# Second-layer attention: the key-head expansion on the Vector engine and its handshake with the score matmuls

A Trainium2 kernel in raw Bass, reviewed for correctness before it was run.

## The reference

~~~python
import numpy as np
import jax
import jax.numpy as jnp
def _softmax(x, axis=-1):
    return jax.nn.softmax(x, axis=axis)
def _gelu(x):
    return jax.nn.gelu(x, approximate=True)
def _silu(x):
    return jax.nn.silu(x)
def _sigmoid(x):
    return jax.nn.sigmoid(x)
def _layernorm(x, axis=-1, eps=1e-05):
    m = jnp.mean(x, axis=axis, keepdims=True)
    v = jnp.var(x, axis=axis, keepdims=True)
    return (x - m) / jnp.sqrt(v + eps)
def _scatter_add(tgt, idx, src, axis=0):
    return tgt.at[idx].add(src)
def _segment_sum(src, seg, n):
    return jax.ops.segment_sum(src, seg, n)
kernel_name = 'mk_vit_tower_cls_d2_tok_img768_r4_fc6875'
def setup_inputs(seed: int=0):
    np.random.seed(seed)
    _w = jnp.asarray
    def _rec_inputs():
        import jax
        import jax.numpy as jnp
        _rk = jax.random.key(seed)
        x = -0.000125008 + 0.999885 * jax.random.normal(jax.random.fold_in(_rk, 1), (8, 1, 256, 256), jnp.float32)
        cls_tok = 0.02 * jax.random.normal(jax.random.fold_in(_rk, 5), (1, 1, 192), jnp.float32)
        return (x, cls_tok)
    x, cls_tok = _rec_inputs()
    def _L0_tok_setup():
        import jax, jax.numpy as jnp
        import numpy as np
        C, H, W = (1, 256, 256)
        P = 32
        D_TOK = 192
        B = 32
        D_PATCH = C * P * P
        def _patchify(x):
            Bx = x.shape[0]
            x = x.reshape(Bx, C, H // P, P, W // P, P)
            x = x.transpose(0, 2, 4, 1, 3, 5)
            return x.reshape(Bx, H // P * (W // P), D_PATCH)
        key = jax.random.key(seed)
        k_x, k_w, k_b = jax.random.split(key, 3)
        x = jax.random.normal(k_x, (B, C, H, W), dtype=jnp.float32)
        bound = 1.0 / np.sqrt(D_PATCH)
        w = jax.random.uniform(k_w, (D_TOK, D_PATCH), jnp.float32, -bound, bound)
        b = jax.random.uniform(k_b, (D_TOK,), jnp.float32, -bound, bound)
        return {'x': x, 'w': w, 'b': b}
    _L0_tok_all = _L0_tok_setup()
    _L0_tok_in = {k: v for k, v in _L0_tok_all.items() if k in ('w', 'b')}
    del _L0_tok_all
    def _L0_attn_setup():
        import jax, jax.numpy as jnp
        import numpy as np
        B, S, D = (2, 1024, 192)
        key = jax.random.key(seed)
        kx, kq, kk, kv, ko = jax.random.split(key, 5)
        x = jax.random.normal(kx, (B, S, D), dtype=jnp.float32)
        Wq = 0.01 * jax.random.normal(kq, (D, D), dtype=jnp.float32)
        Wk = 0.01 * jax.random.normal(kk, (D, D), dtype=jnp.float32)
        Wv = 0.01 * jax.random.normal(kv, (D, D), dtype=jnp.float32)
        Wo = 0.01 * jax.random.normal(ko, (D, D), dtype=jnp.float32)
        return {'x': x, 'Wq': Wq, 'Wk': Wk, 'Wv': Wv, 'Wo': Wo}
    _L0_attn_all = _L0_attn_setup()
    _L0_attn_in = {k: v for k, v in _L0_attn_all.items() if k in ('Wq', 'Wk', 'Wv', 'Wo')}
    del _L0_attn_all
    def _L0_ffn_setup():
        import jax, jax.numpy as jnp
        import numpy as np
        B, T, C = (2, 256, 192)
        H, NE, K = (768, 8, 2)
        key = jax.random.key(seed)
        k1, k2, k3, k4 = jax.random.split(key, 4)
        x = jax.random.normal(k1, (B, T, C), dtype=jnp.float32)
        w_fc = jax.random.normal(k2, (C, H * NE), dtype=jnp.float32) * 0.02
        w_proj = jax.random.normal(k3, (H * NE, C), dtype=jnp.float32) * (0.02 * (2 * 12) ** (-0.5))
        w_gate = jax.random.normal(k4, (C, NE), dtype=jnp.float32) * 0.02
        return {'x': x, 'w_fc': w_fc, 'w_proj': w_proj, 'w_gate': w_gate}
    _L0_ffn_all = _L0_ffn_setup()
    _L0_ffn_in = {k: v for k, v in _L0_ffn_all.items() if k in ('w_fc', 'w_proj', 'w_gate')}
    del _L0_ffn_all
    def _L1_attn_setup():
        import jax, jax.numpy as jnp
        import numpy as np
        NUM_HEADS = 12
        ACT_BITS = 8
        W_BITS = 8
        EXP_COEF = (0.35815147, 0.96963238, 1.0)
        LN2 = 0.6931471805599453
        N_EXP = 30
        def ste_round(x):
            return x + jax.lax.stop_gradient(jnp.round(x) - x)
        def fq_act(x, bits=ACT_BITS):
            mn = jax.lax.stop_gradient(jnp.min(x))
            mx = jax.lax.stop_gradient(jnp.max(x))
            qmax = 2.0 ** bits - 1.0
            scale = jnp.maximum((mx - mn) / qmax, 1e-08)
            zero = jnp.round(-mn / scale)
            q = jnp.clip(ste_round(x / scale) + zero, 0.0, qmax)
            return ((q - zero) * scale, scale)
        def fq_weight(w, bits=W_BITS):
            amax = jax.lax.stop_gradient(jnp.max(jnp.abs(w), axis=1, keepdims=True))
            qmax = 2.0 ** (bits - 1) - 1.0
            scale = jnp.maximum(amax / qmax, 1e-08)
            q = jnp.clip(ste_round(w / scale), -qmax - 1.0, qmax)
            return q * scale
        def int_softmax(x, scale):
            a, b, c = EXP_COEF
            x_int = ste_round(x / scale)
            x_int = x_int - jnp.max(x_int, axis=-1, keepdims=True)
            x0_int = jnp.floor(-LN2 / scale)
            x_int = jnp.maximum(x_int, N_EXP * x0_int)
            qexp = jnp.floor(x_int / x0_int)
            r = x_int - x0_int * qexp
            b_int = jnp.floor(b / a / scale)
            c_int = jnp.floor(c / a / (scale * scale))
            p_int = r * (r + b_int) + c_int
            e = p_int * jnp.exp2(-qexp) * (a * scale * scale)
            return e / jnp.sum(e, axis=-1, keepdims=True)
        key = jax.random.key(seed)
        ks = jax.random.split(key, 5)
        B, N, C = (64, 197, 192)
        x = jax.random.normal(ks[0], (B, N, C), dtype=jnp.float32)
        w_qkv = jax.random.normal(ks[1], (3 * C, C), dtype=jnp.float32) * 0.02
        b_qkv = jax.random.normal(ks[2], (3 * C,), dtype=jnp.float32) * 0.02
        w_proj = jax.random.normal(ks[3], (C, C), dtype=jnp.float32) * 0.02
        b_proj = jax.random.normal(ks[4], (C,), dtype=jnp.float32) * 0.02
        return {'x': x, 'w_qkv': w_qkv, 'b_qkv': b_qkv, 'w_proj': w_proj, 'b_proj': b_proj}
    _L1_attn_all = _L1_attn_setup()
    _L1_attn_in = {k: v for k, v in _L1_attn_all.items() if k in ('w_qkv', 'b_qkv', 'w_proj', 'b_proj')}
    del _L1_attn_all
    def _L1_ffn_setup():
        import jax, jax.numpy as jnp
        import numpy as np
        N_EMBD = 192
        EXPERT_SIZES = [(8, 128), (8, 256)]
        TOP_K = 8
        NORM_TOPK_PROB = True
        EXPERT_WIDTHS = []
        for cnt, w in EXPERT_SIZES:
            EXPERT_WIDTHS += [w] * cnt
        EXPERT_OFFSETS = np.concatenate([[0], np.cumsum(EXPERT_WIDTHS)]).astype(np.int64)
        NUM_EXPERTS = len(EXPERT_WIDTHS)
        TOTAL_WIDTH = int(EXPERT_OFFSETS[-1])
        key = jax.random.key(seed)
        k1, k2, k3, k4 = jax.random.split(key, 4)
        x = jax.random.normal(k1, (1, 512, N_EMBD), dtype=jnp.float32)
        router_w = jax.random.normal(k2, (NUM_EXPERTS, N_EMBD), dtype=jnp.float32) * 0.02
        w1 = jnp.clip(jax.random.normal(k3, (N_EMBD, TOTAL_WIDTH), dtype=jnp.float32) * 0.02, -0.06, 0.06)
        w2 = jnp.clip(jax.random.normal(k4, (TOTAL_WIDTH, N_EMBD), dtype=jnp.float32) * 0.02, -0.06, 0.06)
        return {'x': x, 'router_w': router_w, 'w1': w1, 'w2': w2}
    _L1_ffn_all = _L1_ffn_setup()
    _L1_ffn_in = {k: v for k, v in _L1_ffn_all.items() if k in ('router_w', 'w1', 'w2')}
    del _L1_ffn_all
    return {'x': x, 'cls_tok': cls_tok, 'L0_tok_w': _L0_tok_in['w'], 'L0_tok_b': _L0_tok_in['b'], 'L0_attn_Wq': _L0_attn_in['Wq'], 'L0_attn_Wk': _L0_attn_in['Wk'], 'L0_attn_Wv': _L0_attn_in['Wv'], 'L0_attn_Wo': _L0_attn_in['Wo'], 'L0_ffn_w_fc': _L0_ffn_in['w_fc'], 'L0_ffn_w_proj': _L0_ffn_in['w_proj'], 'L0_ffn_w_gate': _L0_ffn_in['w_gate'], 'L1_attn_w_qkv': _L1_attn_in['w_qkv'], 'L1_attn_b_qkv': _L1_attn_in['b_qkv'], 'L1_attn_w_proj': _L1_attn_in['w_proj'], 'L1_attn_b_proj': _L1_attn_in['b_proj'], 'L1_ffn_router_w': _L1_ffn_in['router_w'], 'L1_ffn_w1': _L1_ffn_in['w1'], 'L1_ffn_w2': _L1_ffn_in['w2']}
def reference(x, cls_tok, L0_tok_w, L0_tok_b, L0_attn_Wq, L0_attn_Wk, L0_attn_Wv, L0_attn_Wo, L0_ffn_w_fc, L0_ffn_w_proj, L0_ffn_w_gate, L1_attn_w_qkv, L1_attn_b_qkv, L1_attn_w_proj, L1_attn_b_proj, L1_ffn_router_w, L1_ffn_w1, L1_ffn_w2):
    import jax
    import jax.numpy as jnp
    def _L0_tok_ref(x, w, b):
        import jax, jax.numpy as jnp
        import numpy as np
        C, H, W = (1, 256, 256)
        P = 32
        D_TOK = 192
        B = 32
        D_PATCH = C * P * P
        def _patchify(x):
            Bx = x.shape[0]
            x = x.reshape(Bx, C, H // P, P, W // P, P)
            x = x.transpose(0, 2, 4, 1, 3, 5)
            return x.reshape(Bx, H // P * (W // P), D_PATCH)
        patches = _patchify(x)
        return jnp.einsum('bld,td->blt', patches, w) + b
    def _L0_attn_ref(x, Wq, Wk, Wv, Wo):
        import jax, jax.numpy as jnp
        import numpy as np
        B, S, D = (2, 1024, 192)
        q = jnp.einsum('bsd,ed->bse', x, Wq) * 0.1
        k = jnp.einsum('bsd,ed->bse', x, Wk) * 0.1
        v = jnp.einsum('bsd,ed->bse', x, Wv)
        attn = jnp.einsum('bqd,bkd->bqk', q, k) * 0.1
        attn = attn * attn + attn
        attn_out = jnp.einsum('bqk,bkd->bqd', attn, v)
        out = jnp.einsum('bsd,ed->bse', attn_out, Wo) * 0.1
        return out
    def _L0_ffn_ref(x, w_fc, w_proj, w_gate):
        import jax, jax.numpy as jnp
        import numpy as np
        B, T, C = (2, 256, 192)
        H, NE, K = (768, 8, 2)
        router_logits = jnp.einsum('btc,ce->bte', x, w_gate)
        router_probs = jax.nn.softmax(router_logits, axis=-1)
        top_p, top_i = jax.lax.top_k(router_probs, K)
        top_p = top_p / jnp.sum(top_p, axis=-1, keepdims=True)
        wf = w_fc.reshape(C, H, NE)
        h_all = jnp.einsum('btc,che->bthe', x, wf)
        h = jnp.take_along_axis(h_all, top_i[:, :, None, :], axis=-1)
        h = jax.nn.gelu(h, approximate=True)
        wp = w_proj.reshape(H, C, NE)
        o_all = jnp.einsum('bthk,hce->btcke', h, wp)
        o = jnp.take_along_axis(o_all, top_i[:, :, None, :, None], axis=-1)[..., 0]
        o = jnp.einsum('btck,btk->btc', o, top_p)
        return o
    def _L1_attn_ref(x, w_qkv, b_qkv, w_proj, b_proj):
        import jax, jax.numpy as jnp
        import numpy as np
        NUM_HEADS = 12
        ACT_BITS = 8
        W_BITS = 8
        EXP_COEF = (0.35815147, 0.96963238, 1.0)
        LN2 = 0.6931471805599453
        N_EXP = 30
        def ste_round(x):
            return x + jax.lax.stop_gradient(jnp.round(x) - x)
        def fq_act(x, bits=ACT_BITS):
            mn = jax.lax.stop_gradient(jnp.min(x))
            mx = jax.lax.stop_gradient(jnp.max(x))
            qmax = 2.0 ** bits - 1.0
            scale = jnp.maximum((mx - mn) / qmax, 1e-08)
            zero = jnp.round(-mn / scale)
            q = jnp.clip(ste_round(x / scale) + zero, 0.0, qmax)
            return ((q - zero) * scale, scale)
        def fq_weight(w, bits=W_BITS):
            amax = jax.lax.stop_gradient(jnp.max(jnp.abs(w), axis=1, keepdims=True))
            qmax = 2.0 ** (bits - 1) - 1.0
            scale = jnp.maximum(amax / qmax, 1e-08)
            q = jnp.clip(ste_round(w / scale), -qmax - 1.0, qmax)
            return q * scale
        def int_softmax(x, scale):
            a, b, c = EXP_COEF
            x_int = ste_round(x / scale)
            x_int = x_int - jnp.max(x_int, axis=-1, keepdims=True)
            x0_int = jnp.floor(-LN2 / scale)
            x_int = jnp.maximum(x_int, N_EXP * x0_int)
            qexp = jnp.floor(x_int / x0_int)
            r = x_int - x0_int * qexp
            b_int = jnp.floor(b / a / scale)
            c_int = jnp.floor(c / a / (scale * scale))
            p_int = r * (r + b_int) + c_int
            e = p_int * jnp.exp2(-qexp) * (a * scale * scale)
            return e / jnp.sum(e, axis=-1, keepdims=True)
        B, N, C = x.shape
        H = NUM_HEADS
        D = C // H
        attn_scale = D ** (-0.5)
        qkv = jnp.einsum('bnc,oc->bno', x, fq_weight(w_qkv)) + b_qkv
        qkv, _ = fq_act(qkv)
        q, _ = fq_act(qkv[:, :, :C])
        k, _ = fq_act(qkv[:, :, C:2 * C])
        v, _ = fq_act(qkv[:, :, 2 * C:])
        q = q.reshape(B, N, H, D).transpose(0, 2, 1, 3)
        k = k.reshape(B, N, H, D).transpose(0, 2, 1, 3)
        v = v.reshape(B, N, H, D).transpose(0, 2, 1, 3)
        attn = jnp.einsum('bhnd,bhmd->bhnm', q, k) * attn_scale
        attn, kv_scale = fq_act(attn)
        attn = int_softmax(attn, kv_scale)
        out = jnp.einsum('bhnm,bhmd->bhnd', attn, v)
        out = out.transpose(0, 2, 1, 3).reshape(B, N, C)
        out, _ = fq_act(out)
        out = jnp.einsum('bnc,oc->bno', out, fq_weight(w_proj)) + b_proj
        out, _ = fq_act(out)
        return out
    def _L1_ffn_ref(x, router_w, w1, w2):
        import jax, jax.numpy as jnp
        import numpy as np
        N_EMBD = 192
        EXPERT_SIZES = [(8, 128), (8, 256)]
        TOP_K = 8
        NORM_TOPK_PROB = True
        EXPERT_WIDTHS = []
        for cnt, w in EXPERT_SIZES:
            EXPERT_WIDTHS += [w] * cnt
        EXPERT_OFFSETS = np.concatenate([[0], np.cumsum(EXPERT_WIDTHS)]).astype(np.int64)
        NUM_EXPERTS = len(EXPERT_WIDTHS)
        TOTAL_WIDTH = int(EXPERT_OFFSETS[-1])
        B, S, D = x.shape
        xt = x.reshape(-1, D)
        T = xt.shape[0]
        logits = jnp.einsum('td,ed->te', xt, router_w)
        probs = jax.nn.softmax(logits, axis=-1)
        topk_w, topk_idx = jax.lax.top_k(probs, TOP_K)
        if NORM_TOPK_PROB:
            topk_w = topk_w / jnp.sum(topk_w, axis=-1, keepdims=True)
        comb = jnp.zeros((T, NUM_EXPERTS), dtype=xt.dtype)
        comb = comb.at[jnp.arange(T)[:, None], topk_idx].add(topk_w)
        out = jnp.zeros_like(xt)
        for e in range(NUM_EXPERTS):
            off = int(EXPERT_OFFSETS[e])
            wd = EXPERT_WIDTHS[e]
            h = jax.nn.gelu(xt @ w1[:, off:off + wd])
            out = out + comb[:, e:e + 1] * (h @ w2[off:off + wd, :])
        return out.reshape(B, S, D)
    h = _L0_tok_ref(x, L0_tok_w, L0_tok_b)
    h = jnp.concatenate([jnp.broadcast_to(cls_tok, (h.shape[0], 1, h.shape[2])), h], axis=1)
    h = h + _L0_attn_ref(_layernorm(h, axis=-1), L0_attn_Wq, L0_attn_Wk, L0_attn_Wv, L0_attn_Wo)
    h = h + _L0_ffn_ref(_layernorm(h, axis=-1), L0_ffn_w_fc, L0_ffn_w_proj, L0_ffn_w_gate)
    h = h + _L1_attn_ref(_layernorm(h, axis=-1), L1_attn_w_qkv, L1_attn_b_qkv, L1_attn_w_proj, L1_attn_b_proj)
    h = h + _L1_ffn_ref(_layernorm(h, axis=-1), L1_ffn_router_w, L1_ffn_w1, L1_ffn_w2)
    return h
_drawn_inputs = setup_inputs
def setup_inputs(seed=0):
    import zlib
    import numpy as np
    out = dict(_drawn_inputs(seed))
    spreads = {}
    factors = {'cls_tok': 8.0,
     'L0_attn_Wq': 8.0,
     'L0_attn_Wk': 8.0,
     'L0_attn_Wv': 8.0,
     'L0_attn_Wo': 8.0,
     'L0_ffn_w_fc': 2.765,
     'L0_ffn_w_proj': 2.701,
     'L0_ffn_w_gate': 3.117,
     'L1_attn_w_qkv': 3.241,
     'L1_attn_b_qkv': 6.027,
     'L1_attn_w_proj': 2.896,
     'L1_ffn_router_w': 3.134}
    for name, (base, spread) in spreads.items():
        noise = np.random.default_rng([zlib.crc32(name.encode()), seed]).standard_normal(out[name].shape)
        drawn = base * np.exp(spread * noise) if base else spread * noise
        out[name] = jnp.asarray(drawn.astype(out[name].dtype))
    for name, factor in factors.items():
        out[name] = (out[name] * factor).astype(out[name].dtype)
    return out
~~~

## The kernel before

This version deadlocked:

~~~text
DeadlockException: Deadlock detected!
simulate(): machine quiescent with 25 timeline(s) still parked — deadlock:
  core 0 I-102: parked on SemWait { wait: SyncWait { sync_type: semaphore, id: 221, ant_name: Some("pv_cls_mm"), wait_mode: sem_ge_imm, wait_value: Some(1), wait_reg: None }, receive_overhead_ns: 0 }
  core 0 I-1802: parked on SemWait { wait: SyncWait { sync_type: semaphore, id: 200, ant_name: Some("k_heads_ready"), wait_mode: sem_ge_imm, wait_value: Some(1), wait_reg: None }, receive_overhead_ns: 12 }
  core 0 I-185: parked on SemWait { wait: SyncWait { sync_type: semaphore, id: 203, ant_name: Some("v_raw_ready"), wait_mode: sem_ge_imm, wait_value: Some(2), wait_reg: None }, receive_overhead_ns: 8 }
  core 0 I-3267: parked on SemWait { wait: SyncWait { sync_type: semaphore, id: 208, ant_name: Some("sc_mm"), wait_mode: sem_ge_imm, wait_value: Some(2), wait_reg: None }, receive_overhead_ns: 8 }
  core 0 I-3269: parked on DeviceAcquire { device: Engine { engine: Activation, component: WAIT_STAGE }, role: OTHER, parts: DeviceParts { mask: 65535, mode: 0 } }
  core 0 I-3271: parked on DeviceAcquire { device: Engine { engine: Activation, component: WAIT_STAGE }, role: OTHER, parts: DeviceParts { mask: 65535, mode: 0 } }
  core 0 I-3273: parked on DeviceAcquire { device: Engine { engine: Activation, component: WAIT_STAGE }, role: OTHER, parts: DeviceParts { mask: 65535, mode: 0 } }
[cut]
~~~

Parts that the change does not touch are left out, as marked.

~~~python
from contextlib import ExitStack
import concourse.bass as bass
from concourse import mybir
F32 = mybir.dt.float32
BF16 = mybir.dt.bfloat16
F32R = mybir.dt.float32r
I32 = mybir.dt.int32
ALU = mybir.AluOpType
ACT = mybir.ActivationFunctionType
X = mybir.AxisListType.X
XY = mybir.AxisListType.XY
B, D, PATCH = 8, 192, 64
S = PATCH + 1
KC, DC = 2, 96
DM = 2 * (D - 128)
NT = 5
HALF = 4 * S
NH, HD, HC = 12, 16, 6
TOKK = 8
EPS = 1e-5
HT = 128
MAGIC = 12582912.0
QMAX, SMIN = 255.0, 1e-8
# ... lines 24 to 26 left out
ROWS = 50
OFFSET = 192.0
LR = 38
SLOT = 32
def build(nc, t):
    with ExitStack() as ctx:
        def sb(name, shape, dt=F32):
            return ctx.enter_context(nc.sbuf_tensor(name, shape, dt))
        def sem(name):
            return ctx.enter_context(nc.semaphore(name))
        PB = [ctx.enter_context(nc.psum_tensor(f"bank{i}", [128, 512], F32)) for i in range(8)]
        class Area:
            def __init__(self, name, words):
                self.raw, self.at, self.words = sb(name, [128, words]), 0, words
            def take(self, p, shape):
# ... lines 42 to 46 left out
                self.at += n
                names = "abcd"[:len(shape)]
                return flat.rearrange(f"p ({' '.join(names)}) -> p {' '.join(names)}", **dict(zip(names[1:], shape[1:])))
            def again(self):
# ... lines 51 to 62 left out
        ident_bf = sb("ident_bf", [128, 128], BF16)
        head_mask = sb("head_mask", [DC, HC])
        cls_mask = sb("cls_mask", [DC, KC, SLOT])
        h = sb("h", [128, NT, D])
# ... lines 67 to 108 left out
        comb_dram = [nc.dram_tensor(f"comb{y}_dram", (n, B * S), F32).ap() for y, n in enumerate((E0, E1))]
# ... lines 110 to 121 left out
        qkv = attn1_area.take(DC, [6, B, S])
        qkv_int = sb("qkv_int", [DC, 6, B, S], BF16)
        k_heads = attn1_area.take(DC, [6, B * S]).rearrange("p a b -> p (a b)").bitcast(BF16).rearrange(
            "p (j b h s) -> p j b h s", j=KC, b=B, h=HC)
        q_cls = sb("q_cls", [DC, KC, B, SLOT], BF16)
        last_mask = sb("last_mask", [LR, NH])
# ... lines 128 to 136 left out
        quot = hidden_area.take(128, [ROWS, S // 2 + 1]).rearrange("p r s -> p (r s)").bitcast(BF16)[:, 0:ROWS * S].rearrange(
            "p (r s) -> p r s", s=S)
        e_t = attn1_area.take(128, [4 * HC, 128])
        e_cls = attn1_area.take(S, [2, 128])
        v_raw = attn1_area.take(LR, [B, HC, HD])
        v_last = attn1_area.take(LR, [4, NH, 2, HD + 1])
        e_last = hidden_area.take(LR, [4, 128])
# ... lines 144 to 259 left out
        q_cls_ready = sem("q_cls_ready")
        k_heads_ready = sem("k_heads_ready")
        v1_ones = sem("v1_ones")
        v_zero = sem("v_zero")
# ... lines 264 to 308 left out
        CHUNKS = [(0, 14), (14, 26), (26, 38), (38, 50)]
        TURN_BANKS = [(1, 2), (3, 0), (1, 2), (3, 0)]
        ET_ACT = [4, 8, 11, 14]
        ET_DVE = [0, 0, 1, 2]
        PAIR_COLS = NH * 2 * (HD + 1)
        SUMS = [2, 3, 4, 5]
        PAIRS = [(0, 1), (6, 7)]
        MADE = (1, 2)
# ... lines 317 to 322 left out
        LOAD_TILES = [T0] * E0 + [4] * 6
        LOADS = len(LOAD_TILES)
        TILES = [[Tile(0, x // T0, x // T0, x % T0 == 0, x // T0, x % T0) for x in range(E0 * T0)],
                 [Tile(1, 8 + x // 2, x // 2, x % 2 == 0, E0 + x // 4, x % 4) for x in range(16)]
                 + [Tile(1, x - 16, x - 8, True, E0 + x // 4, x % 4) for x in range(16, 24)]]
        ENTRIES = []
        for tiles in TILES:
            order = [("h", 0), ("h", 1), ("w", 0)]
            for x in range(2, len(tiles)):
                order += [("w", tiles[x].turn)] * (tiles[x].first and tiles[x].made) + [("h", x)]
            ENTRIES.append(order)
# ... lines 334 to 344 left out
        K_HEADS_ACT = (4, 5)
        block = ctx.enter_context(nc.Block())
        @block.sync
        def _(sp):
# ... lines 349 to 368 left out
            def load1(n):
                sp.wait_ge(w_lo_done[n % 2], 4 * ((E0 + n) // 2))
                if n == 1:
                    sp.wait_ge(pv_cls_mm, 1)
                    sp.wait_ge(e_ready, len(CHUNKS))
                load(n % 2, t["fc1"][(n + 2) % 6], t["pj1"][(n + 2) % 6], 4)
            load0(2)
# ... lines 376 to 398 left out
        def _(pool):
            pool.dma_start(tok_bias[:], t["tok_bias"].partition_broadcast(128)).then_inc(bias_in, 16)
            pool.dma_start(h[0:B, 4, :], t["cls_tok"].partition_broadcast(B)).then_inc(bias_in, 16)
            pool.dma_start(ident[:], t["ident"]).then_inc(consts_in, 16)
            pool.dma_start(head_mask[:], t["head_mask"]).then_inc(consts_in, 16)
            pool.dma_start(cls_mask[:], t["cls_mask"]).then_inc(consts_in, 16)
            pool.dma_start(last_mask[:], t["last_mask"]).then_inc(consts_in, 16)
# ... lines 406 to 426 left out
            for i in range(4):
                for b in range(2):
                    for q in range(2):
                        pool.tensor_tensor(v_last[:, i, q::2, b, 0:HD], v_raw[:, 2 * i + b], own[:, q::2].broadcast_to([LR, HC, HD]),
                                           ALU.mult).then_inc(v_last_ready, 1)
                pool.tensor_scalar(v_last[:, i, :, :, HD], own.broadcast_to([LR, NH, 2]), 1.0, 0.0, ALU.mult,
# ... lines 433 to 441 left out
        def _(pe):
# ... lines 443 to 495 left out
            def ffn(y, n_exp):
# ... lines 497 to 536 left out
                entry("w", 0)
                for x in range(len(tiles)):
                    if x + 2 < len(tiles):
                        for e in entries_of(y, x + 2):
                            entry(*e)
# ... lines 542 to 588 left out
                if b % 4 == 3:
                    last.then_inc(s0_mm, 1)
            pe.wait_ge(v0_ready, 4)
            for n in range(2):
                pe.wait_ge(a0_ready, n + 1)
                for j in range(KC):
                    bank = PB[(6, 0)[n] + j]
                    for b in range(4 * n, 4 * n + 4):
                        last = pe.matmul(bank[0:DC, (b % 4) * S:(b % 4 + 1) * S], v0[:, b, j * DC:(j + 1) * DC],
                                         a0[:, b, :], start=True, stop=True)
                    last.then_inc(o0_mm, 1)
            pe.wait_ge(wint_ready, 1)
            turn_weights(0)
            pe.wait_ge(o0_ready, 5)
            o0_cols = o0.rearrange("p j b s -> p j (b s)")
            for i in range(NT):
                lhs = o0_cols[:, :, 2 * S * i + 1:2 * S * i + 129] if i < 4 else o0_cls
                last = mm_kc(PB[(6, 7, 0)[i // 2]][0:rows(i), (i % 2) * D:(i % 2 + 1) * D],
                             lambda kc: lhs[:, kc, :], lambda kc: w_l0[:, 3, kc, :])
                if i % 2 or i == 4:
                    last.then_inc(y0_mm, 1)
            turn_weights(1)
            fill(14, 1)
            pe.wait_ge(wint_t_ready, 6)
            transpose_x(1)
            gate(1, w_gate0, E0)
            wait_split_x(1)
            ffn(0, E0)
            turn_back(0)
            fill(34)
            transpose_x(2)
            fill(16)
            wait_split_x(2)
            for j in range(6):
                for n in range(2):
                    g = 2 * j + n
                    if g >= 8:
                        pe.wait_ge(qkv_ready, g - 7)
                    for kc in range(KC):
                        for part, x in enumerate((xt_hi, xt_lo)):
                            mm = pe.matmul(PB[g % 8][0:DC, 0:HALF], w_qkv_t[:, kc, j * DC:(j + 1) * DC],
                                           x[0:DC, kc, n * HALF:(n + 1) * HALF], start=kc + part == 0, stop=kc + part == 2)
                    mm.then_inc(qkv_mm, 1)
            statistics(0, stat_q[:].rearrange("p a j -> p (a j)"), 12, DC)
            def turn_v():
                own = [ident_bf[0:DC, 0:DC].rearrange("p (h q d) -> p h q d", q=2, d=HD)[:, :, q] for q in range(2)]
                pe.wait_ge(v_int_ready, 1)
                pe.wait_ge(ident_ready, 1)
                for n in range(2):
                    for what in range(3):
                        bank = PB[2 * what + n]
                        for b in range(4 * n, 4 * n + 4):
                            for kc in range(KC):
                                v = qkv_int[:, 4 + kc, b, :]
                                if what == 0:
                                    at = (b % 4) * D + kc * DC
                                    last = pe.transpose(bank[:, :].bitcast(BF16)[0:S, at:at + DC], v, ident_bf[0:DC, 0:DC])
                                else:
                                    even, odd = ((v[:, 1:S], v[:, 0:S - 1]),
                                                 (v[:, 0:1].broadcast_to([DC, 32]), v[:, S - 1:S].broadcast_to([DC, HC])))[what - 1]
                                    at, m, z = ((b % 4) * KC + kc) * (DC // 2), (64, 32)[what - 1], (128, LR)[what - 1]
                                    pe.matmul(bank[0:m, at:at + DC // 2], even, own[0], start=True, stop=True)
                                    last = pe.matmul(bank[m:z, at:at + DC // 2], odd, own[1], start=True, stop=True)
                        last.then_inc(v1_mm, 1)
            pe.wait_ge(q_cls_ready, 1)
            for b in range(B):
                lo = SLOT * (b % 4)
                last = mm_kc(PB[1][lo:lo + SLOT, (b // 4) * S:(b // 4 + 1) * S], lambda kc: q_cls[:, kc, b, :],
                             lambda kc: qkv_int[:, 2 + kc, b, :])
            last.then_inc(sc_mm, 1)
            pe.wait_ge(k_heads_ready, 1)
            pe.wait_ge(k_heads_act, len(K_HEADS_ACT))
            for i in range(4):
                for kc in range(KC):
                    g = 2 * i + kc
                    if g >= 6:
                        pe.wait_ge(sc_ready, g - 4)
                    bank = PB[2 + g % 6]
                    for b in (2 * i, 2 * i + 1):
                        lo = (b % 2) * PATCH
                        last = pe.matmul(bank[lo:lo + PATCH, 0:HC * S], qkv_int[:, kc, b, patch_at(b):patch_at(b) + PATCH],
                                         k_heads[:, kc, b, :, :], start=True, stop=True)
                    last.then_inc(sc_mm, 1)
            turn_v()
            pe.wait_ge(sc_ready, 9)
            statistics(1, stat_s[:], 2, 128)
            def turn_rows(c):
                pe.wait_ge(e_ready, c + 1)
                if c == 0:
                    for r in range(2):
                        last = pe.transpose(PB[0][0:S, r * 128:(r + 1) * 128], sc[:, r, :], ident[:])
                    last.then_inc(et_mm, 1)
                if c == 1:
                    pe.wait_ge(e_cls_ready, 1)
                if c >= 2:
                    pe.wait_ge(et_act, ET_ACT[c - 2])
                flat = sc[:, 2 + NH * c:2 + NH * (c + 1), :].rearrange("p r s -> p (r s)")
                for g, bank in enumerate(TURN_BANKS[c]):
                    for k in ((0, 1, 2, 3), (4, 5))[g]:
                        at = (k % 4) * 128
                        last = pe.transpose(PB[bank][:, at:at + 128], flat[:, 2 * S * k + 1:2 * S * k + 129], ident[:])
                    if g:
                        for parity in range(2):
                            last = pe.matmul(PB[bank][32 * parity:32 * parity + HC, 256:384],
                                             flat[:, (2 * S - 1) * parity::2 * S], ident[:], start=True, stop=True)
                    last.then_inc(et_mm, 1)
            def times_v(i):
                pe.wait_ge(et_act, ET_ACT[i])
                if ET_DVE[i]:
                    pe.wait_ge(et_dve, ET_DVE[i])
                pe.wait_ge(v_last_ready, 5 * (i + 1))
                pe.matmul(PB[4 + i][:, 0:PAIR_COLS], e_last[:, i, :], v_last[:, i].rearrange("p h b d -> p (h b d)"),
                          start=True, stop=False, skip_group_check=True)
                for k in range(HC):
                    last = pe.matmul(PB[4 + i][:, k * 4 * (HD + 1):(k + 1) * 4 * (HD + 1)], e_t[:, HC * i + k, :],
                                     v_pairs[:, i, 2 * k:2 * k + 2, :, :].rearrange("p h b d -> p (h b d)"),
                                     start=False, stop=True, skip_group_check=True)
                last.then_inc(pv_mm, 1)
            def times_v_cls():
                for b in range(B):
                    for kc in range(KC):
                        at = (2 * b + kc) * NH
                        last = pe.matmul(PB[1][0:DC, at:at + NH], v1_flat[:, b, kc * DC:(kc + 1) * DC],
                                         e_cls[:, b // 4, SLOT * (b % 4):SLOT * (b % 4) + NH], start=True, stop=True)
                last.then_inc(pv_cls_mm, 1)
            pe.wait_ge(v1_ready, 10)
            turn_rows(0)
            turn_rows(1)
            turn_rows(2)
            times_v(0)
            turn_rows(3)
            times_v(1)
            times_v(2)
            times_v_cls()
            times_v(3)
            statistics(2, stat_o[:], 10, 128)
            pe.wait_ge(o1_ready, 1)
            for i in range(4):
                for kc in range(KC):
                    at = (i % 2) * 256 + kc * 128
                    last = pe.transpose(PB[1 + i // 2][:, :].bitcast(BF16)[0:DC, at:at + 128],
# ... lines 730 to 746 left out
        def _(act):
# ... lines 748 to 801 left out
            def ffn(y):
# ... lines 803 to 826 left out
                entry("w", 0)
                for x in range(len(tiles)):
                    if x >= 2:
                        for e in entries_of(y, x):
# ... lines 831 to 839 left out
            def sums_out(layer):
                act.wait_ge(pj_mm[layer], len(TILES[layer]))
                for c in range(KC):
                    act.activation(xt[:, c, 0:HALF], PB[SUMS[2 * c]][:, 0:HALF], ACT.Copy).then_inc(sum_act, 1)
# ... lines 844 to 893 left out
            act.wait_ge(k_int_ready, 1)
            for head in K_HEADS_ACT:
                act.activation(k_heads[:, :, :, head, :], qkv_int[:, 2:4], ACT.Copy,
                               scale=head_mask[:, head:head + 1]).then_inc(k_heads_act, 1)
            act.wait_ge(sc_mm, 1)
            act.activation(sc[:, 0:2, :], PB[1][:, 0:2 * S].rearrange("p (h s) -> p h s", s=S),
                           ACT.Copy).then_inc(sc_ready, 1)
            for g in range(8):
                act.wait_ge(sc_mm, g + 2)
                act.activation(sc[:, 2 + HC * g:2 + HC * (g + 1), :],
                               PB[2 + g % 6][:, 0:HC * S].rearrange("p (h s) -> p h s", s=S),
                               ACT.Copy).then_inc(sc_ready, 1)
            for n in range(2):
                whole = PB[n][:, :].bitcast(BF16)[0:S, 0:4 * D].rearrange("p (b h d) -> p b h d", b=4, h=NH)
                of_pairs, left_out = (PB[k][0:p, 0:2 * D].rearrange("p (b h d) -> p b h d", b=4, h=HC)
                                      for k, p in ((2 + n, 128), (4 + n, LR)))
                act.wait_ge(v1_mm, 3 * n + 1)
# ... lines 911 to 938 left out
            def turned_rows(c, g):
                act.wait_ge(et_mm, 2 + 2 * c + g)
                bank, at = PB[TURN_BANKS[c][g]], HC * c + 4 * g
                n = (4, 2)[g]
                act.activation(e_t[:, at:at + n, :], bank[:, 0:n * 128].rearrange("p (r q) -> p r q", q=128),
                               ACT.Copy).then_inc(et_act, 1)
                if g:
                    act.wait_ge(e_last_zero, 1)
                    for p in (slice(0, HC), slice(32, 32 + HC)):
                        act.activation(e_last[p, c, :], bank[p, 256:384], ACT.Copy).then_inc(et_act, 1)
            act.wait_ge(quot_bias_ready, 1)
# ... lines 950 to 986 left out
        def _(dve):
            steps = [0]
            def then(ins):
                steps[0] += 1
                ins.then_inc(dve_done, 1)
                dve.wait_ge(dve_done, steps[0])
            def settle(ins):
                steps[0] += 1
                ins.then_inc(dve_done, 1)
            def token_stats(r, i):
                settle(dve.bn_stats(bn6[0:rows(i), i, :], h[0:rows(i), i, :]))
            def layernorm(r):
                dve.wait_ge(dve_done, steps[0])
                for i in range(NT):
                    last = dve.bn_aggr(mv[0:rows(i), i, :], bn6[0:rows(i), i, :])
                    if i < NT - 1:
                        settle(last)
                dve.wait_ge(dve_done, steps[0])
                last.then_inc(mv_ready, 1)
                dve.wait_ge(mv_ready, r + 1)
                then(dve.tensor_scalar(var_eps[:], mv[:, :, 1], EPS, None, ALU.add))
                dve.wait_ge(std_ready, r + 1)
                then(dve.reciprocal(rstd[:], std[:]))
# ... lines 1010 to 1031 left out
            def route(r, n, k, out):
# ... lines 1033 to 1035 left out
                for i in range(NT):
                    settle(dve.max(logits[:, i, n:n + 8], logits[:, i, 0:n]))
                dve.wait_ge(dve_done, steps[0])
                dve.tensor_tensor(below[:, :, 0:n + 8], logits[:, :, 0:n + 8],
                                  logits[:, :, n:n + 1].broadcast_to([128, NT, n + 8]), ALU.subtract).then_inc(soft_in, 1)
# ... lines 1041 to 1046 left out
                settle(dve.tensor_reduce(rsum[:], probs[:, :, n:n + k], X, ALU.add))
                dve.wait_ge(dve_done, steps[0])
                settle(dve.reciprocal(rinv[:], rsum[:]))
                then(dve.scalar_tensor_tensor(out[:], left[:, :, 0:n], -2.0e38, probs[:, :, 0:n], ALU.is_lt, ALU.mult))
# ... lines 1051 to 1062 left out
            def ffn(y, n_exp):
                tiles = TILES[y]
                for x in range(len(tiles)):
                    tile, k = tiles[x], ENTRIES[y].index(("h", x))
                    if tile.made:
# ... lines 1068 to 1085 left out
            def add_sums(layer):
                dve.wait_ge(pj_mm[layer], len(TILES[layer]))
                for c in range(KC):
                    dve.tensor_copy(xt[:, c, HALF:2 * HALF], PB[SUMS[2 * c + 1]][:, 0:HALF]).then_inc(sum_dve, 1)
# ... lines 1090 to 1099 left out
            def statistics(r, n, p):
# ... lines 1101 to 1103 left out
                return PB[7][:, 0:n]
            def step(ins):
                steps[0] += 1
                ins.then_inc(dve_done, 1)
                return steps[0]
            def after(n):
                dve.wait_ge(dve_done, n)
            def scale_of(name, top, negmin, factor=None):
                if factor is None:
                    then(dve.tensor_scalar(col(name), top, negmin, 1.0 / QMAX, ALU.add, ALU.mult))
                    then(dve.tensor_scalar(col(name), col(name), SMIN, None, ALU.max))
                else:
                    then(dve.scalar_tensor_tensor(col(name), top, negmin, factor, ALU.add, ALU.mult))
# ... lines 1117 to 1134 left out
            for i in range(4):
                dve.wait_ge(tok_mm, i + 1)
                settle(dve.tensor_tensor(h[:, i, :], PB[i][:, 0:D], tok_bias[:], ALU.add))
                if i:
                    dve.wait_ge(dve_done, steps[0] - 1)
                    token_stats(0, i - 1)
            token_stats(0, 4)
            dve.wait_ge(dve_done, steps[0])
            token_stats(0, 3)
            layernorm(0)
            dve.wait_ge(consts_in, 80)
            dve.tensor_copy(ident_bf[:], ident[:]).then_inc(ident_ready, 1)
            dve.wait_ge(dve_done, steps[0])
            dve.wait_ge(wq_in, 32)
            then(dve.tensor_reduce(wq_amax[:], wq_raw[:], X, ALU.max, apply_absolute_value=True))
# ... lines 1150 to 1154 left out
            for j in range(KC):
                for n in range(2):
                    dve.wait_ge(k0_mm, 2 * j + n + 1)
                    dve.tensor_scalar(half(k0, j, n), PB[4 + 2 * j + n][0:DC, 0:HALF].rearrange("p (b s) -> p b s", s=S),
                                      0.1, None, ALU.mult).then_inc(k0_ready, 1)
            for piece in range(3):
                weights_lo(0, piece)
# ... lines 1162 to 1175 left out
            route(0, E0, 2, comb0)
            ffn(0, E0)
            add_sums(0)
            layernorm(2)
            split_x(2)
            for j in range(6):
                dve.wait_ge(qkv_ready, 2 * j + 2)
                settle(dve.tensor_reduce(stat_q[:, 0, j:j + 1], qkv[:, j], XY, ALU.max))
                last = dve.tensor_reduce(stat_q[:, 1, j:j + 1], qkv[:, j], XY, ALU.min, negate=True)
                if j < 5:
                    settle(last)
            dve.wait_ge(dve_done, steps[0])
            last.then_inc(stat_ready, 1)
            g_q = statistics(0, 12, DC)
            then(dve.tensor_reduce(ext[:], g_q.rearrange("p (a j) -> p a j", j=2), X, ALU.max))
            settle(dve.tensor_reduce(col("gmax"), ext[:, 0:3], X, ALU.max))
            then(dve.tensor_reduce(col("gneg"), ext[:, 3:6], X, ALU.max))
            scale_of("s1", col("gmax"), col("gneg"))
            qq, kk, v = (qkv[:, 2 * part:2 * part + 2] for part in range(3))
            s2, s2i = col("s2"), col("s2_inv")
            def scaled(x, inv):
                return step(dve.tensor_scalar(x, x, inv, MAGIC, ALU.mult, ALU.add))
            def clipped(out, x, top):
                return dve.tensor_scalar(out, x, MAGIC, top, ALU.subtract, ALU.min)
            dve.tensor_scalar(col("s1_z"), col("gneg"), col("s1_inv"), MAGIC, ALU.mult, ALU.add).then_inc(s1_ready, 1)
            exts = step(dve.tensor_scalar(ext_t[:], ext[:], col("s1_inv"), MAGIC, ALU.mult, ALU.add))
            q_scaled = scaled(qq, colp("s1_inv", DC))
            dve.wait_ge(s1_ready, 1)
            step(dve.tensor_scalar(col("s1_hi"), col("s1_z"), -1.0, MAGIC + QMAX, ALU.mult, ALU.add))
            step(dve.tensor_scalar(col("s1_lo"), col("s1_z"), MAGIC + QMAX, None, ALU.subtract))
            tops = step(dve.tensor_scalar(col("s1_step"), col("s1"), 1.0 / QMAX, None, ALU.mult))
            k_scaled = scaled(kk, colp("s1_inv", DC))
            after(tops)
            step(dve.tensor_scalar(ext_c[:, 0:3], ext_t[:, 0:3], MAGIC, col("s1_hi"), ALU.subtract, ALU.min))
            exts = step(dve.tensor_scalar(ext_c[:, 3:6], ext_t[:, 3:6], MAGIC, col("s1_lo"), ALU.subtract, ALU.max))
            q_clipped = step(clipped(qq, qq, colp("s1_hi", DC)))
            after(exts)
            ranges = step(dve.tensor_tensor(s2, ext_c[:, 0:3], ext_c[:, 3:6], ALU.add))
            after(k_scaled)
            k_clipped = step(clipped(kk, kk, colp("s1_hi", DC)))
            after(ranges)
            scales = step(dve.tensor_scalar(s2, s2, col("s1_step"), SMIN, ALU.mult, ALU.max))
            dve.wait_ge(v_act, 2)
            clipped(v, v, colp("s1_hi", DC)).then_inc(v_dve, 1)
            after(scales)
            then(dve.reciprocal(s2i, s2))
            dve.tensor_scalar(col("ratio"), s2i, col("s1"), None, ALU.mult).then_inc(s2_ready, 1)
            dve.wait_ge(s2_ready, 1)
            zeros_at = step(dve.tensor_tensor(col("s2_z"), ext_c[:, 3:6], col("ratio"), ALU.mult))
            q_scaled = scaled(qq, colp("ratio", DC, 0))
            after(zeros_at)
            zeros_at = step(dve.tensor_scalar(col("s2_z"), col("s2_z"), MAGIC, None, ALU.add))
            k_scaled = scaled(kk, colp("ratio", DC, 1))
            after(zeros_at)
            then(dve.tensor_scalar(col("s2_hi"), col("s2_z"), -1.0, MAGIC + QMAX, ALU.mult, ALU.add))
            q_int = step(clipped(qkv_int[:, 0:2], qq, colp("s2_hi", DC, 0)))
            after(k_scaled)
            clipped(qkv_int[:, 2:4], kk, colp("s2_hi", DC, 1)).then_inc(k_int_ready, 1)
            after(q_int)
            for kc in range(KC):
                q = cls_cols(qkv_int[:, kc].rearrange("p b s -> p (b s)")).unsqueeze(3).broadcast_to([DC, 4, 2, SLOT])
                own = cls_mask[:, kc, :].unsqueeze(1).unsqueeze(1).broadcast_to([DC, 4, 2, SLOT])
                last = dve.tensor_tensor(q_cls[:, kc].rearrange("p (i b) m -> p i b m", b=2), q, own, ALU.mult)
                if kc == 0:
                    settle(last)
            dve.wait_ge(dve_done, steps[0])
            last.then_inc(q_cls_ready, 1)
            dve.wait_ge(k_int_ready, 1)
            for head in range(HC):
                if head not in K_HEADS_ACT:
                    step(dve.tensor_scalar(k_heads[:, :, :, head, :], qkv_int[:, 2:4], head_mask[:, head:head + 1], None,
                                           ALU.mult))
            dve.wait_ge(v_act, 3)
            heads_done = steps[0]
            added = step(dve.tensor_scalar(v, v, MAGIC, None, ALU.add))
            after(heads_done)
            after(added)
            clipped(qkv_int[:, 4:6], v, colp("s2_hi", DC, 2)).then_inc(v_int_ready, 1)
            for g in range(9):
                a, z = (HC * g - 4, HC * g + 2) if g else (0, 2)
                dve.wait_ge(sc_ready, g + 1)
                settle(dve.tensor_reduce(row_hi[:, a:z], sc[:, a:z, :], X, ALU.max))
                settle(dve.tensor_reduce(group_lo[:, g:g + 1], sc[:, a:z, :], XY, ALU.min, negate=True))
            dve.wait_ge(dve_done, steps[0])
            then(dve.tensor_reduce(stat_s[:, 0:1], row_hi[:], X, ALU.max))
            dve.tensor_reduce(stat_s[:, 1:2], group_lo[:], X, ALU.max).then_inc(stat_ready, 1)
            then(dve.tensor_copy(g_s[:], statistics(1, 2, 128)))
            then(dve.tensor_tensor(col("qk"), c[:, columns["s2"][0]:columns["s2"][0] + 1],
                                   c[:, columns["s2"][0] + 1:columns["s2"][0] + 2], ALU.mult))
            then(dve.tensor_scalar(col("qk"), col("qk"), float(HD) ** -0.5, None, ALU.mult))
            scale_of("sa", g_s[:, 0:1], g_s[:, 1:2], col("qk"))
            dve.tensor_tensor(col("alpha"), col("qk"), col("sa_inv"), ALU.mult).then_inc(alpha_ready, 1)
            dve.wait_ge(alpha_ready, 1)
            zero_of("sa", g_s[:, 1:2], col("alpha"))
            settle(dve.tensor_scalar(col("sa_lo"), col("sa_lo"), MAGIC, None, ALU.add))
            settle(dve.tensor_scalar(col("sa_hi"), col("sa_hi"), MAGIC, None, ALU.add))
            then(dve.tensor_scalar(row_hi[:], row_hi[:], col("alpha"), MAGIC, ALU.mult, ALU.add))
            then(dve.tensor_scalar(row_hi[:], row_hi[:], col("sa_lo"), col("sa_hi"), ALU.max, ALU.min))
            exp_t, exp_r, exp_g, exp_f = (col(n) for n in ("exp_t", "exp_r", "exp_g", "exp_f"))
            then(dve.tensor_scalar(exp_t, exp_k[:], col("sa_inv"), None, ALU.mult))
            then(dve.tensor_scalar(exp_t[:, 2:3], exp_t[:, 2:3], col("sa_inv"), None, ALU.mult))
            then(dve.tensor_scalar(exp_r, exp_t, MAGIC, MAGIC, ALU.add, ALU.subtract))
            then(dve.tensor_tensor(exp_g, exp_r, exp_t, ALU.is_gt))
            then(dve.tensor_tensor(exp_f, exp_r, exp_g, ALU.subtract))
            then(dve.tensor_scalar(col("neg_x0"), exp_f[:, 0:1], -256.0, None, ALU.max))
            settle(dve.tensor_scalar(col("neg_x0_30"), col("neg_x0"), float(N_EXP), None, ALU.mult))
            then(dve.reciprocal(col("neg_inv_x0"), col("neg_x0")))
            dve.tensor_scalar(col("quot_bias"), col("neg_inv_x0"), -0.5, OFFSET - 0.5, ALU.mult,
                              ALU.add).then_inc(quot_bias_ready, 1)
            def distance(n):
                a, z = CHUNKS[n]
                s = sc[:, a:z, :]
                top = row_hi[:, a:z].unsqueeze(2).broadcast_to([128, z - a, S])
                if n < 3:
                    dve.wait_ge(t_ready, n + 1)
                else:
                    dve.wait_ge(last_t_ready, 1)
                then(dve.scalar_tensor_tensor(neg_n[:, a:z, :], s, col("sa_lo"), top, ALU.max, ALU.subtract))
                dve.tensor_scalar(neg_n[:, a:z, :], neg_n[:, a:z, :], 0.0, col("neg_x0_30"), ALU.min,
                                  ALU.max).then_inc(n_ready, 1)
            def remainder(n):
                a, z = CHUNKS[n]
                dve.wait_ge(quot_ready, n + 1)
                dve.scalar_tensor_tensor(sc[:, a:z, :], quot[:, a:z, :], col("x0"), neg_n[:, a:z, :], ALU.mult,
                                         ALU.add).then_inc(rem_ready, 1)
            def exponential(n):
                a, z = CHUNKS[n]
                dve.wait_ge(sq_ready, n + 1)
                if n < 3:
                    dve.wait_ge(pow2_ready, n + 1)
                else:
                    dve.wait_ge(last_pow2_ready, 1)
                return dve.scalar_tensor_tensor(sc[:, a:z, :], sc[:, a:z, :], col("poly_c"), pow2[:, a:z, :],
                                                ALU.add, ALU.mult)
            def turned_rows(c):
                dve.wait_ge(et_mm, 2 + 2 * c)
                dve.tensor_copy(e_t[:, HC * c:HC * c + 4, :],
                                PB[TURN_BANKS[c][0]][:, :].rearrange("p (r q) -> p r q", q=128)).then_inc(et_dve, 1)
            distance(0)
            settle(dve.tensor_scalar(col("half_b"), exp_f[:, 1:2], 0.5, None, ALU.mult))
            settle(dve.tensor_scalar(col("x0"), col("neg_x0"), -1.0, None, ALU.mult))
            distance(1)
            dve.wait_ge(dve_done, steps[0])
            settle(dve.tensor_tensor(col("half_b2"), col("half_b"), col("half_b"), ALU.mult))
            dve.scalar_tensor_tensor(col("sq_bias"), col("neg_x0"), OFFSET, col("half_b"), ALU.mult,
                                     ALU.add).then_inc(sq_bias_ready, 1)
# ... lines 1322 to 1336 left out
            def output(i):
# ... lines 1338 to 1340 left out
                for b in range(2):
                    lo = PATCH * b
                    settle(dve.tensor_tensor(o1[lo:lo + PATCH, i], acc[lo:lo + PATCH, :, b, 0:HD],
                                             o_inv[lo:lo + PATCH, i, :, b].unsqueeze(2).broadcast_to([PATCH, NH, HD]),
                                             ALU.mult))
                dve.wait_ge(dve_done, steps[0])
                settle(dve.tensor_reduce(stat_o[:, i:i + 1], o1[:, i], XY, ALU.max))
                last = dve.tensor_reduce(stat_o[:, 5 + i:6 + i], o1[:, i], XY, ALU.min, negate=True)
# ... lines 1349 to 1365 left out
            flat = o1[:].rearrange("p i h d -> p (i h d)")
            dve.wait_ge(dve_done, steps[0])
            last.then_inc(stat_ready, 1)
            g_o = statistics(2, 10, 128)
# ... lines 1370 to 1378 left out
            then(dve.tensor_scalar(flat, flat, col("so_hi"), MAGIC, ALU.min, ALU.add))
            dve.tensor_scalar(o1_int[:].rearrange("p i f -> p (i f)"), flat, MAGIC, None, ALU.subtract).then_inc(o1_ready, 1)
            dve.tensor_scalar(o1_t[:, :, 512:520].rearrange("p j b -> p b j"),
                              o_cls[:].rearrange("p (b j) -> p b j", j=KC), MAGIC, None, ALU.subtract).then_inc(ocls_ready, 1)
            dve.wait_ge(wint_t_ready, 6)
            then(dve.tensor_scalar(proj_scale[:], proj_scale[:], col("so"), None, ALU.mult))
            dve.wait_ge(bq_in, 32)
            for g in range(3):
# ... lines 1387 to 1396 left out
            last = dve.tensor_reduce(stat_y[0:B, 3:4], cls_y, X, ALU.min, negate=True)
            dve.wait_ge(dve_done, steps[0])
            last.then_inc(stat_ready, 1)
            g_y = statistics(3, 4, 128)
# ... lines 1401 to 1411 left out
            for n, i in enumerate((4, 0, 1, 2, 3)):
                if n < 4 and n != 2:
                    dve.wait_ge(dve_done, steps[0] - (2, 2, 0, 3)[n])
                token_stats(3, i)
            layernorm(3)
# ... lines 1417 to 1420 left out
def lay_out(np, x, cls_tok, L0_tok_w, L0_tok_b, L0_attn_Wq, L0_attn_Wk, L0_attn_Wv, L0_attn_Wo, L0_ffn_w_fc,
# ... lines 1422 to 1429 left out
    a = {
# ... lines 1431 to 1444 left out
        "pj1": L1_ffn_w2.reshape(6, 4, 128, D).transpose(0, 2, 1, 3),
        "row_pick": np.concatenate([(np.arange(128)[:, None] == np.arange(n)).astype(np.float32) for n in (E0, E1)], axis=1),
        "ident": np.eye(128, dtype=np.float32),
        "fold": np.concatenate([np.eye(DM // 2, dtype=np.float32)] * 2),
        "head_mask": (feature[:, None] == np.arange(HC)).astype(np.float32),
        "cls_mask": (feature[:, None, None] + HC * np.arange(KC)[:, None] == column).astype(np.float32),
        "last_mask": (2 * (np.arange(LR)[:, None] % 32) + (np.arange(LR)[:, None] >= 32) == np.arange(NH)).astype(np.float32),
    }
    return {k: np.ascontiguousarray(v) for k, v in a.items()}
def kernel(**inputs):
# ... lines 1455 to 1459 left out
    t = {k: nc.dram_tensor(k + "_dram", v.shape, mybir.dt.from_np(v.dtype), kind="ExternalInput").ap()
         for k, v in arrays.items()}
    t["out"] = nc.dram_tensor("out_dram", (B, S, D), F32, kind="ExternalOutput").ap()
# ... lines 1463 to 1466 left out
~~~

## The change

The score matmuls need the per-head masked keys in `k_heads`. Four heads are written by the Vector engine and two by the Scalar engine. The change gives each of the four Vector writes its own increment of `k_heads_ready` and makes the Tensor engine wait for all of them. The private step counter and its extra wait are no longer needed around the value path, so the value quantisation can follow the heads directly.

~~~diff
--- before.py
+++ after.py
@@ -655,9 +655,9 @@
                 lo = SLOT * (b % 4)
                 last = mm_kc(PB[1][lo:lo + SLOT, (b // 4) * S:(b // 4 + 1) * S], lambda kc: q_cls[:, kc, b, :],
                              lambda kc: qkv_int[:, 2 + kc, b, :])
             last.then_inc(sc_mm, 1)
-            pe.wait_ge(k_heads_ready, 1)
+            pe.wait_ge(k_heads_ready, HC - len(K_HEADS_ACT))
             pe.wait_ge(k_heads_act, len(K_HEADS_ACT))
             for i in range(4):
                 for kc in range(KC):
                     g = 2 * i + kc
@@ -1242,14 +1242,12 @@
             last.then_inc(q_cls_ready, 1)
             dve.wait_ge(k_int_ready, 1)
             for head in range(HC):
                 if head not in K_HEADS_ACT:
-                    step(dve.tensor_scalar(k_heads[:, :, :, head, :], qkv_int[:, 2:4], head_mask[:, head:head + 1], None,
-                                           ALU.mult))
+                    dve.tensor_scalar(k_heads[:, :, :, head, :], qkv_int[:, 2:4], head_mask[:, head:head + 1], None,
+                                      ALU.mult).then_inc(k_heads_ready, 1)
             dve.wait_ge(v_act, 3)
-            heads_done = steps[0]
             added = step(dve.tensor_scalar(v, v, MAGIC, None, ALU.add))
-            after(heads_done)
             after(added)
             clipped(qkv_int[:, 4:6], v, colp("s2_hi", DC, 2)).then_inc(v_int_ready, 1)
             for g in range(9):
                 a, z = (HC * g - 4, HC * g + 2) if g else (0, 2)
~~~

## The check

The check is the build for the chip, then a run in the instruction-level simulator with its race detector on. The run must end, and the outputs must be finite and agree with the reference within bounds. The ways it can end:

A. it passes
B. a data race: two accesses to the same memory (SBUF, PSUM or DRAM) that nothing orders, a PSUM bank conflict among them
C. a semaphore race: a wait that different increments can meet, or an increment or clear that is not ordered with a wait and can change what the wait sees
D. deadlock or hang: instructions wait on each other for ever, whether the build finds the cycle, the simulator stops, or the run times out
E. NaN or inf turns up in an output or on the way
F. wrong values: finite, but they differ from the reference by more than the check allows
G. a read of memory that was never written or still holds another tile's data, or an access out of bounds
H. the build refuses the kernel: no space, an operand or instruction that the hardware rules do not allow, or a check of the builder such as low-precision accumulation
I. the chip stops the program with an error

## The review, before the run

**The handshake itself.** `HC` is 6 and `K_HEADS_ACT` is `(4, 5)`. The Vector loop therefore issues four `then_inc(k_heads_ready, 1)`, and PE waits for `HC - len(K_HEADS_ACT)` = 4. The Scalar engine adds 2 to `k_heads_act`, and PE waits for 2. Both waits need every increment, so no subset can meet them. The cause of the old hang, a wait on a semaphore that nothing raised, is gone.

**The dropped `after(heads_done)`.** The heads no longer count in `steps[0]`, so later `dve_done` waits stay consistent. The next Vector instruction touches `v = qkv[:, 4:6]`, not `k_heads`. `after(added)` still orders the add before `clipped(qkv_int[:, 4:6], v, ...)`. Safe.

**Reuse of `attn1_area`.** By size, `qkv` and `k_heads` are 3120 words each. If the later tiles restart the area, `v_raw` and `v_last` fall on `k_heads`. They derive from `v1_mm` results, which PE issues after it has waited for all heads and read them. Safe through PE.

**Heads written by two engines.** The Vector and Scalar engines write disjoint head slices, and both read `qkv_int[:, 2:4]` after `k_int_ready`. Safe.

**PSUM banks of the scores.** Score group g goes to `PB[2 + g % 6]`, so g = 0..7 use banks 2, 3, 4, 5, 6, 7, 2, 3. The Scalar engine drains them in order. `sc_ready` reaches 1 for the class rows and g + 2 for group g. For g = 6 and 7, PE waits for `sc_ready` 2 and 3, which correctly frees banks 2 and 3 from groups 0 and 1.

**PSUM banks of `turn_v`, the least trusted place.** PE calls `turn_v()` directly after group 7, and `pe.wait_ge(sc_ready, 9)` comes only after that call. Inside, `bank = PB[2 * what + n]` gives banks 0, 2, 4 and then 1, 3, 5. The waits inside are `v_int_ready` and `ident_ready` only.

The `sc_ready` values needed before those banks may be overwritten are:
- bank 2 (group 6): 8
- bank 4 (group 2): 4
- bank 3 (group 7): 9
- bank 5 (group 3): 5

The strongest value PE has seen is 3.

`v_int_ready` does not supply the missing order. The Vector engine raises it after `v_act` 3 and the clip, before its own loop over `sc_ready`. The Scalar code shown from `k_int_ready` through the score copies to the `v1_mm` wait contains no `v_act` increment. `v_act` 3 must therefore come earlier, since `turn_v` depends on it. `ident_ready` dates from the first layer.

So PE's `start=True` matmuls into banks 2 to 5 and the Scalar copies `sc[:, 2 + HC * g:...]` from `PB[2 + g % 6]` have nothing between them.

The timing is tight as well. A 390-column Scalar copy from PSUM costs about (172 + 390)/1.2 ≈ 470 ns. A warm score group is two 390-column matmuls, about 330 ns, so the drain lags. When PE finishes group 7 the drain may be several groups behind, and only eight transposes into bank 0 come before bank 2 is written. The Trainium skill's "PSUM — Partial Sum Buffer" page says a TensorE write and a ScalarE read in the same bank and quadrant collide, with no arbitration by the hardware. The earlier hang stopped PE before this code, so it had never run in this form.

**Bank 1 and bank 0.** The class scores in bank 1 are covered by `sc_ready` ≥ 2. Bank 0's last visible use is a qkv group that the qkv statistics already waited for. Safe.

**Later phases.** `turn_rows(0)` comes after `v1_ready` 10. `turn_rows(2)` and `turn_rows(3)` wait for `et_act` 4 and 8, matching four increments per chunk for chunks 0 and 1. `times_v_cls` reuses bank 1 after `times_v(2)` has waited for chunk 2's copies. No cycle is visible.

**Numerics and operands.** The head multiply is unchanged; only its semaphore differs. No new operand shapes appear.

Chances: A 12%, B 76%, C 2%, D 3%, E 1%, F 4%, G 1%, H 0.5%, I 0.5%.

Forecast: B

## The result

The version failed with a data race.

~~~text
PsumBankConflict: PSUM bank conflict (core 0): Activation READ(bank2) and the earlier PE WRITE(bank2) both use PSUM bank 2, partitions 0-31, and nothing orders them: the earlier instruction is PE instruction #1348 and engine Activation is only synchronized with PE instructions through #1329. Two engines may not access one 2048-byte PSUM bank within the same 32-partition quadrant at the same time, reads included and whether or not their bytes overlap (here partitions 0-63 on PE and 0-127 on Activation): the bank is one single-ported RAM per partition and the hardware does not arbitrate. On trn2 the NEFF runs to completion and NRT reports TRAINIUM_NC_ERROR_TYPE_PSUM_COLLISION (NRT_EXEC_COMPLETED_WITH_ERR, code 1004), a colliding read can return corrupted data and a colliding Activation or DVE write is mostly dropped; measured for every pairing of a PE write, an Activation read or write and a DVE read or write in one block, clean across quadrants and across banks. Order the two with a semaphore wait, or put them on different banks. (neuron-cc's scheduler fences such pairs, in a pass concourse does not run; Tile serializes the accesses to each PSUM bank.)
Prior Instruction I-1839 :  PE Matmult out=[dt.float32@bank2_set+192:[[512, 64], [1, 48]]] in=[dt.bfloat16@ident_bf_set:[[128, 96], [32, 3], [1, 16]], dt.bfloat16@qkv_int_set+2211:[[3120, 96], [1, 64]]] start_tensor_calc=True stop_tensor_calc=True tile_size=(128, 64) tile_position=(0, 0) 
Current Instruction I-3279 : ACT Activation wait:S[sc_mm]>=8 out=[dt.float32@score_area_set+2470:[[3250, 128], [1, 390]]] in=[dt.float32@bank2_set:[[512, 128], [1, 390]], 0, 1, 0] func=ActivationFunctionType.Copy  update:S[sc_ready]++1
~~~

## The repair

A later version passed the same check. Against the failing version:

~~~diff
--- before.py
+++ after.py
@@ -663,20 +663,20 @@
                     g = 2 * i + kc
                     if g >= 6:
                         pe.wait_ge(sc_ready, g - 4)
                     bank = PB[2 + g % 6]
                     for b in (2 * i, 2 * i + 1):
                         lo = (b % 2) * PATCH
                         last = pe.matmul(bank[lo:lo + PATCH, 0:HC * S], qkv_int[:, kc, b, patch_at(b):patch_at(b) + PATCH],
                                          k_heads[:, kc, b, :, :], start=True, stop=True)
                     last.then_inc(sc_mm, 1)
+            pe.wait_ge(sc_ready, 9)
             turn_v()
-            pe.wait_ge(sc_ready, 9)
             statistics(1, stat_s[:], 2, 128)
             def turn_rows(c):
                 pe.wait_ge(e_ready, c + 1)
                 if c == 0:
                     for r in range(2):
                         last = pe.transpose(PB[0][0:S, r * 128:(r + 1) * 128], sc[:, r, :], ident[:])
                     last.then_inc(et_mm, 1)
                 if c == 1:
                     pe.wait_ge(e_cls_ready, 1)
~~~

## Why

**The fault.** After the eight score groups, the failing version runs:

`turn_v()`
`pe.wait_ge(sc_ready, 9)`

The wait that proves all score banks have been copied out comes after the call that writes into some of those banks again.

**Who uses bank 2.** Score group g goes to `bank = PB[2 + g % 6]`, so group 6 goes to bank 2. The Scalar engine copies it out with `PB[2 + g % 6][:, 0:HC * S]` after `act.wait_ge(sc_mm, g + 2)`. For g = 6 that is `sc_mm` >= 8, the wait the tool prints. The output offset agrees: 2470 = 38 × 65, and row 38 is `2 + HC * g` with g = 6.

In `turn_v`, `bank = PB[2 * what + n]` gives bank 2 for n = 0, what = 1. The prior instruction writes at +192, which is `((b % 4) * KC + kc) * (DC // 2)` for b = 2, kc = 0. Its `qkv_int` offset 2211 = 4 × 520 + 2 × 65 + 1 is the same trip, the `v[:, 1:S]` operand.

**The instruction count.** The Scalar engine is synchronised with PE through #1329, which fits the last matmul of group 6, the one that raises `sc_mm` to 8. PE then issues:
- 2 matmuls of group 7
- 8 transposes for what = 0
- 4 matmuls each for b = 0 and b = 1 of what = 1
- the first matmul of b = 2

That is 2 + 8 + 8 + 1 = 19, and 1329 + 19 = 1348, the number in the message. In the order the tool reports, PE's writes to columns 0 to 239 of bank 2 on partitions 0-63 came before the Scalar engine's read of group 6.

**Why nothing ordered them.** Before `turn_v`, the strongest drain value PE has waited for is `pe.wait_ge(sc_ready, g - 4)` at g = 7, which is 3. Group 6 is drained only at 8. The waits inside `turn_v`, `v_int_ready` and `ident_ready`, do not depend on the score copies.

**The change under review.** The `k_heads_ready` handshake is not the cause. Four increments meet a wait for 4, and PE now passes the wait where the earlier run hung. That let PE reach `turn_v`. The removed `heads_done` wait concerns only the Vector engine and has no part in the conflict.

**The repair.** It moves `pe.wait_ge(sc_ready, 9)` above `turn_v()`. The increments of `sc_ready` shown come from the Scalar engine in order: one for the class rows and eight for the groups. The value 9 therefore means every score read of banks 1 to 7 is finished. This cures the race: the scores can no longer be overwritten before they are copied. It adds no cycle, because the nine copies wait only for `sc_mm`, which PE has fully raised by then. Removing the later line loses nothing, since `statistics(1, ...)` still follows the wait. The repaired version passed the check.

**Not settled.** Banks 3, 4 and 5 lacked order by the same reasoning, but the run stopped at bank 2. How far the final output would have been off is not shown.

## On a chip

It can do harm on a chip. The tool message and the Trainium skill's "PSUM — Partial Sum Buffer" page say that a TensorE write and a ScalarE read in one bank and quadrant at the same time collide without arbitration, ending in status 1004 with possibly corrupted reads. By the code, a PE write that lands before the copy also replaces those of group 6's scores that it covers, even if the two never meet in one cycle; how often either happens on silicon is not run.

## The review in hindsight

The review chose the right letter and the right place. What decided it was comparing what PE had waited for with what each reused bank needed: "The strongest value PE has seen is 3", against 8 for bank 2 (group 6). It then checked that `v_int_ready` does not supply the order, by noting that the Vector engine raises it before its own loop over `sc_ready`. Its remark that only eight transposes into bank 0 precede the first write of bank 2 matches the instruction count in the tool message.

One statement went further than its evidence. "The earlier hang stopped PE before this code, so it had never run in this form" rests on one run of one version, which says nothing about other versions. The forecast did not depend on it.

## What to carry to other kernels

When a change removes a hang, check the code after the old stopping point as if it were new. For every PSUM bank used again, write down, for each engine that reads it, the semaphore value that proves its last read is done and compare it with the highest value of that semaphore the next writer has waited for at that line. A wait of the right value placed after the call that reuses the bank does not protect it.
